# A change to a kernel

A Trainium2 kernel in raw Bass. Each change is traced through the code before it is run; then its result is given, and at the end why.

## The inputs

From the reference program:

~~~python
kernel_name = 'mk_xattn_ffn_d1_seqx_r4_d2e700'
~~~

The reference program's inputs, by name, type and shape:

~~~text
x: float32 [4, 512, 256]
ctx_1024: float32 [4, 64, 256]
L0_xattn_Wq: float32 [256, 256]
L0_xattn_bq: float32 [256]
L0_xattn_Wk: float32 [256, 256]
L0_xattn_bk: float32 [256]
L0_xattn_Wv: float32 [256, 256]
L0_xattn_bv: float32 [256]
L0_xattn_We: float32 [256, 256]
L0_xattn_be: float32 [256]
L0_ffn_router_w: float32 [256, 8]
L0_ffn_router_b: float32 [8]
L0_ffn_expert_up: float32 [8, 1024, 256]
L0_ffn_expert_down: float32 [8, 256, 1024]
~~~

## The kernel

This version passes the check below. Parts that the changes do not touch are left out, as marked.

~~~python
from contextlib import ExitStack
import concourse.bass as bass
from concourse import mybir
from concourse.alu_op_type import AluOpType as ALU
F32 = mybir.dt.float32
F32R = mybir.dt.float32r
BF16 = mybir.dt.bfloat16
I32 = mybir.dt.int32
U32 = mybir.dt.uint32
ACT = mybir.ActivationFunctionType
AX_X = mybir.AxisListType.X
P = 128
B, L, D = 4, 512, 256
S, H, HE = 64, 16, 16
NE, FF, TOPK = 8, 1024, 2
T = B * L
LT = L // P
NTOK = T // P
KD = D // P
KF = FF // P
MINT = 2
NT = T * TOPK // P + MINT * (NE - TOPK)
NTAB = NT + 3
EPS = 1e-5
SCALE = HE ** -0.5
XROW = D + NE
COLS = NTOK
MAPC = NE * COLS + 32
_at = 0
CONST = {}
for _name, _n in (("ident", P), ("iota", P), ("upper", P), ("ones", P), ("head", 8), ("densel", 2 * 32),
                  ("tile", 1), ("tile2", 1), ("step", COLS - 1), ("flip", NE), ("token", NTOK), ("spare", 1),
                  ("power", 16), ("expert", NE), ("sel", 8 * P), ("feat", KD * P)):
    CONST[_name] = (_at, _at + _n)
    _at += _n
NCONST = _at
EARLY = CONST["sel"][0]
def constants():
    import numpy as np
    c = np.zeros((P, NCONST), np.float32)
    p = np.arange(P)
    def part(name):
        a, b = CONST[name]
        return c[:, a:b]
    part("ident")[:] = np.eye(P)
    part("iota")[:] = np.arange(P)
    part("upper")[:] = p[:, None] < p[None, :]
    part("ones")[:] = 1
    part("head")[:] = p[:, None] // HE == np.arange(8)
    sel = part("sel").reshape(P, 8, P)
    feat = part("feat").reshape(P, KD, P)
    for r in range(32):
        for j in range(8):
            sel[r, j] = (r % H) == 2 * j + p // S
        head = 8 * (r // 2 % 2) + 2 * (r // 4 % 4) + r % 2
        for k in range(KD):
# ... lines 57 to 69 left out
def build(nc, x, ctx_t, ctx_t2, wq, wk, wv, we, bqk, bv, be, router_w, router_b, up, down, const, out, rows):
    with ExitStack() as ctx:
        def sb(name, shape, dt=F32):
            return ctx.enter_context(nc.sbuf_tensor(name, shape, dt))
        def ps(name, shape, dt=F32):
            return ctx.enter_context(nc.psum_tensor(name, shape, dt))
        def sem(name):
            return ctx.enter_context(nc.semaphore(name))
        cst = sb("cst", [P, NCONST])
        def c(name):
            a, b = CONST[name]
            return cst[:, a:b]
# ... lines 82 to 92 left out
        one_r = sb("one_r", [64, P], F32R)
        bias = sb("bias", [P, 2, KD])
        bv_b = sb("bv_b", [P, D])
        v_b = sb("v_b", [P, D])
        ctxT = sb("ctxT", [P, KD, B * S])
        ctxT2 = sb("ctxT2", [P, KD, B, 2 * S])
        kT_h, kT_l = sb("kT_h", [P, KD, B * S]), sb("kT_l", [P, KD, B * S])
        v_all = sb("v_all", [P, B, D])
        xall = sb("xall", [P, NTOK, D])
        stat1 = sb("stat1", [P, NTOK, 6])
        mv1 = sb("mv1", [P, NTOK, 2])
        var1 = sb("var1", [P, NTOK])
        rstd1 = sb("rstd1", [P, NTOK])
        xn = sb("xn", [P, LT, D])
        xnT_h, xnT_l = sb("xnT_h", [P, KD, L], F32R), sb("xnT_l", [P, KD, L], F32R)
        qk_h, qk_l = sb("qk_h", [P, 2, KD, L], F32R), sb("qk_l", [P, 2, KD, L], F32R)
        q_h, q_l = qk_h[:, 0, :, :], qk_l[:, 0, :, :]
        kbd_h, kbd_l = (part[:, 1, :, :].rearrange("p k (h s) -> p k h s", h=8) for part in (qk_h, qk_l))
        vbd = sb("vbd", [P, 8, 32])
        nmax = sb("nmax", [P, LT, H])
        nmx = sb("nmx", [P, LT, P])
        nmxT = sb("nmxT", [P, L], F32R)
        prob = sb("prob", [P, 4, L])
        wraw = prob
# ... lines 117 to 137 left out
        seen = sb("seen", [P, NE])
# ... lines 139 to 149 left out
        on = sb("on", [P, NE])
# ... lines 151 to 166 left out
        se = sb("se", [P, 4], I32)
        less_r, more_r = sb("less_r", [32, NE], F32R), sb("more_r", [32, NE], F32R)
        x_early = [part.rearrange("p (t n) -> p t n", t=2) for part in
                   (ctxT2[:, :, :, :].rearrange("p k b s -> p (k b s)")[:, 0:2 * XROW],
                    v_all[:, :, :].rearrange("p b n -> p (b n)")[:, 0:2 * XROW])]
        h_early = prob[:, :, :].rearrange("p i l -> p (i l)")
        he_h, he_l = (part[:, :, :, :].rearrange("p a k l -> p (a k l)") for part in (qk_h, qk_l))
        raw = xall[:, :, :].rearrange("p t d -> p (t d)")
        hbuf = raw01[:, 0, :]
        y = [x2T[:, n, :, :].rearrange("p k l -> p (k l)") for n in (0, 2)]
        osb = x2T[:, 1, :, :].rearrange("p k l -> p (k l)")
        xT_h, xT_l = xnT_h[:, 0, 0:D], xnT_l[:, 0, 0:D]
        hT_h = q_h[:, :, :].rearrange("p k l -> p (k l)")
        hT_l = q_l[:, :, :].rearrange("p k l -> p (k l)")
        bankM = ps("bankM", [P, 512])
        bankA = ps("bankA", [P, 2, 512])
        bankB0 = ps("bankB0", [P, 512])
        bankB1 = ps("bankB1", [P, 512])
        bankC = ps("bankC", [P, 3, 512])
        bankB = [bankB0, bankB1]
# ... lines 187 to 196 left out
        a_const, a_wsplit, a_k, a_v, a_xT, a_q, a_nmT, a_exp = (
            sem(n) for n in "a_const a_wsplit a_k a_v a_xT a_q a_nmT a_exp".split())
# ... lines 199 to 202 left out
        v_wsplit, v_k, v_stat1, v_var1, v_xn, v_xT, v_q, v_max = (
            sem(n) for n in "v_wsplit v_k v_stat1 v_var1 v_xn v_xT v_q v_max".split())
# ... lines 205 to 214 left out
        g_zero, g_kbd, g_vbd, g_rstd1, g_rstd2, g_rw, v_one, v_w01 = (
            sem(n) for n in "g_zero g_kbd g_vbd g_rstd1 g_rstd2 g_rw v_one v_w01".split())
        g_gi, g_si, a_be, v_be, g_vb = (
            sem(n) for n in "g_gi g_si a_be v_be g_vb".split())
        p_kv, p_xT, p_q, p_s, p_nmT, p_sT, p_av, p_denT = (
            sem(n) for n in "p_kv p_xT p_q p_s p_nmT p_sT p_av p_denT".split())
        p_rdT, p_bc, p_proj, p_x2T, p_lg, p_pos, p_map, p_lgT = (
            sem(n) for n in "p_rdT p_bc p_proj p_x2T p_lg p_pos p_map p_lgT".split())
        p_fin, p_tab, p_fxT, p_fhT, p_up, p_dn = (
            sem(n) for n in "p_fin p_tab p_fxT p_fhT p_up p_dn".split())
        block = ctx.enter_context(nc.Block())
        @block.sync
        def _(sp):
            x_t = x.rearrange("(t p) d -> p t d", p=P)
            sp.dma_start(xall[:, 0:LT, :], x_t[:, 0:LT, :]).then_inc(d_x0, 16)
            sp.dma_start(cst[:, 0:EARLY], const[:, 0:EARLY]).then_inc(d_const, 16)
            def rows_of(a):
                return a.rearrange("(k p) n -> p k n", p=P)
            def raw_w(n):
                return wraw[:, n, :].rearrange("p (k n) -> p k n", k=KD)
            sp.dma_start(raw_w(1), rows_of(wk)).then_inc(d_k, 16)
            sp.dma_start(ctxT[:, :, :], rows_of(ctx_t)).then_inc(d_k, 16)
            sp.dma_start(bias[:, :, :], bqk.rearrange("p (j k) -> p j k", k=KD)).then_inc(d_k, 16)
            sp.dma_start(raw_w(0), rows_of(wq)).then_inc(d_q, 16)
            sp.dma_start(xall[:, LT:NTOK, :], x_t[:, LT:NTOK, :]).then_inc(d_x, 16)
            sp.dma_start(raw_w(2), rows_of(wv)).then_inc(d_v, 16)
            sp.dma_start(ctxT2[:, :, :, :].rearrange("p k b s -> p k (b s)"), rows_of(ctx_t2)).then_inc(d_v, 16)
            sp.dma_start(raw_w(3), rows_of(we)).then_inc(d_we, 16)
            sp.dma_start(cst[:, EARLY:NCONST], const[:, EARLY:NCONST]).then_inc(d_sel, 16)
            sp.wait_ge(g_rw, 1)
            sp.dma_start(rw[:, :, 0:NE], rows_of(router_w)).then_inc(d_w, 16)
            sp.dma_start(bv_b[:, :], bv.rearrange("(a n) -> a n", a=1).broadcast_to([P, D])).then_inc(d_w, 16)
            sp.dma_start(be_b[:, :], be.rearrange("(a n) -> a n", a=1).broadcast_to([64, D])).then_inc(d_w, 16)
            sp.dma_start(rb[:, :], router_b.rearrange("(a n) -> a n", a=1).broadcast_to([P, NE])).then_inc(d_w, 16)
            sp.wait_ge(g_zero, 2)
            zeros = zero_r[:, :].bitcast(F32)
            zeros_d = zeros.rearrange("p (a n) -> p a n", a=1).broadcast_to([P, KD, P])
            sp.dma_start(rows[T:T + P, 0:D].rearrange("p (a n) -> p a n", a=KD), zeros_d).then_inc(d_zero, 16)
            sp.dma_start(rows[T:T + P, D:XROW], zeros[:, 0:NE]).then_inc(d_zero, 16)
            sp.dma_start(rows[T - L:T, :].rearrange("(p t) (a n) -> p (t a) n", p=P, n=88),
                         zeros[:, 0:88].rearrange("p (a n) -> p a n", a=1).broadcast_to([P, 3 * LT, 88])).then_inc(d_zero, 16)
            sp.dma_start(out[T:T + P, :].rearrange("p (a n) -> p a n", a=KD), zeros_d).then_inc(d_zero, 16)
            def load01(i):
                if not (isinstance(i, int) and i == 0):
                    sp.wait_ge(v_w01, 2 * i)
                sp.dma_start(raw01[:, 0, :], up[bass.ds(i, 1)].rearrange("a p n -> (a p) n")).then_inc(d_raw01, 16)
                sp.dma_start(raw01[:, 1, :], down[bass.ds(i, 1)].rearrange("a p n -> (a p) n")).then_inc(d_raw01, 16)
            def store(g):
                sp.wait_ge(v_x1, 2 * g + 2)
                sp.dma_start(out[bass.ds(g * L, L), :].rearrange("(t p) d -> p t d", p=P),
                             xall[:, bass.ds(g * LT, LT), :]).then_inc(d_x1, 16)
                sp.wait_ge(v_comb, g + 1)
                if isinstance(g, int) and g == B - 1:
                    for e in range(2):
                        sp.wait_ge(d_early[e], 32)
                sp.dma_start(rows[bass.ds(g * L, L), :].rearrange("(t p) d -> p t d", p=P),
                             xr[:, :, :]).then_inc(d_rows, 16)
            load01(0)
            with sp.Fori(1, B) as i:
                load01(i)
                store(i - 1)
            store(B - 1)
            sp.wait_ge(d_x1, 16 * B)
            for e in range(2, NE):
                for q in range(8):
                    if e > 2 and q % 2 == 0:
                        sp.wait_ge(v_wlo, 8 + 4 * (e - 3) + q // 2 + 1)
                    src = (up if q < 4 else down)[2 * e + q // 2 % 2]
                    sp.dma_start(raw[:, q * 512:(q + 1) * 512], src[:, (q % 2) * 512:(q % 2 + 1) * 512])\
                        .then_inc(d_rawu if q < 4 else d_rawd, 16)
        @block.gpsimd
        def _(pool):
# ... lines 287 to 291 left out
            g.memset(rdm[:, :, :], 0.0).then_inc(g_zero, 1)
            def rstd(out_, var_, n):
                return g.tensor_tensor(out_, var_, c("power")[:, 0:n], ALU.pow)
            def halves_rstd2(b):
                for n in range(2):
                    pool.wait_ge(v_var2, 2 * b + n + 1)
                    rstd(rstd2[:, 2 * n:2 * n + 2], var2[:, 2 * n:2 * n + 2], 2).then_inc(g_rstd2, 1)
            def key_blocks(b):
                pool.wait_ge(a_k, 2)
                pool.wait_ge(v_k, 2)
                if not (isinstance(b, int) and b == 0):
                    pool.wait_ge(p_sT, 8 * b)
                for part, src in ((kbd_h, kT_h), (kbd_l, kT_l)):
                    for k in range(KD):
                        cols = src[:, k, bass.ds(b * S, S)].rearrange("p (a s) -> p a s", a=1)
                        g.tensor_tensor(part[:, k, :, :], cols.broadcast_to([P, 8, S]),
                                        c("head").rearrange("p (h a) -> p h a", a=1).broadcast_to([P, 8, S]),
                                        ALU.mult).then_inc(g_kbd, 1)
            def value_blocks(b):
                pool.wait_ge(a_v, 2)
                if not (isinstance(b, int) and b == 0):
                    pool.wait_ge(p_av, 16 * b)
                g.tensor_tensor(v_b[:, :], v_all[:, bass.ds(b, 1), :].rearrange("p a n -> p (a n)"), bv_b[:, :], ALU.add)\
                    .then_inc(g_vb, 1)
                pool.wait_ge(g_vb, b + 1)
                g.tensor_tensor(vbd[:, :, :].rearrange("p j (h e) -> p j h e", h=2),
                                v_b[:, :].rearrange("p (j h e) -> p j h e", h=2, e=HE),
                                c("densel")[:, 0:2].rearrange("p (a h b) -> p a h b", a=1, b=1)
                                .broadcast_to([P, 8, 2, HE]), ALU.mult).then_inc(g_vbd, 1)
            pool.wait_ge(d_const, 16)
            pool.wait_ge(v_var1, 1)
# ... lines 323 to 329 left out
            def settle():
                g.tensor_tensor(prime[0:1, 2:3], prime[0:1, 3:4], prime[0:1, 3:4], ALU.add)
# ... lines 332 to 344 left out
            def add_early(e, t):
                pool.wait_ge(a_ye, 2 * e + t + 1)
                if e or t:
                    pool.wait_ge(d_add, 32 * e + 16 * t)
                g.indirect_dma_start(out, bass.IndirectOffsetOnAxis(se[:, 2 * e + t:2 * e + t + 1], 0),
                                     xn[:, 2 * e + t, :], None,
                                     bounds_check=T + P - 1, compute_op=ALU.add).then_inc(d_add, 16)
# ... lines 352 to 355 left out
            pool.wait_ge(d_rows, 16 * B)
            def gather(t, ring, nth, col=None):
                if col is None:
                    col = pool.value_load(tcol_i[:, bass.ds(t, 1)], min_val=0, max_val=MAPC - 1)
# ... lines 360 to 369 left out
            def add(t, n):
                col = pool.value_load(tcol_i[:, bass.ds(t, 1)], min_val=0, max_val=MAPC - 1)
                g.tensor_copy(idx_s[:, n:n + 1], slot[:, bass.ds(col, 1)]).then_inc(g_si, 1)
                pool.wait_ge(g_si, t + 1)
                pool.wait_ge(d_add, 16 * t + 64)
                pool.wait_ge(v_y, t + 1)
                settle()
                g.indirect_dma_start(out, bass.IndirectOffsetOnAxis(idx_s[:, n:n + 1], 0), y[n], None,
                                     bounds_check=T + P - 1, compute_op=ALU.add).then_inc(d_add, 16)
# ... lines 379 to 402 left out
        def _(act):
            a = nc.scalar
            def attention_constants():
                act.wait_ge(d_const, 16)
                a.activation(upper_bf[:, :], c("upper"), ACT.Identity).then_inc(a_const, 1)
                a.activation(ones_bf[:, :], c("ones"), ACT.Identity).then_inc(a_const, 1)
                act.wait_ge(d_sel, 16)
                a.activation(sel_r[:, :, :], c("sel").rearrange("p (j n) -> p j n", j=8), ACT.Identity)\
                    .then_inc(a_const, 1)
                a.activation(feat_r[:, :, :], c("feat").rearrange("p (j n) -> p j n", j=KD), ACT.Identity)\
                    .then_inc(a_const, 1)
            def weight_high(part, n):
                a.activation(part[:, :, :], wraw[:, n, :].rearrange("p (k n) -> p k n", k=KD), ACT.Identity)\
                    .then_inc(a_wsplit, 1)
            def keys():
                for k in range(KD):
                    act.wait_ge(p_kv, k + 1)
                    act.wait_ge(d_k, 48)
                    a.activation(kT_h[:, k, :].bitcast(F32R), bankC[:, k, 0:B * S], ACT.Identity, bias=bias[:, 1, k:k + 1])\
                        .then_inc(a_k, 1)
            def values(n):
                act.wait_ge(p_kv, 3 + n)
                a.activation(v_all[:, 2 * n:2 * n + 2, :].rearrange("p b d -> p (b d)"), bankA[:, n, :], ACT.Identity)\
                    .then_inc(a_v, 1)
            def x_high(b, n):
                bank = bankA[:, 1, :] if isinstance(b, int) and b == 0 and n else bankB1
                act.wait_ge(p_xT, 2 * b + n + 1)
                a.activation(xnT_h[:, :, n * 256:(n + 1) * 256].rearrange("p k (t l) -> p t k l", t=2),
                     bank[:, :].rearrange("p (t k l) -> p t k l", t=2, k=KD), ACT.Identity).then_inc(a_xT, 1)
            def q_high(b):
                for n, k in enumerate((1, 0)):
                    act.wait_ge(p_q, KD * b + n + 1)
                    a.activation(q_h[:, k, :], bankB[k][:, :], ACT.Identity, bias=bias[:, 0, k:k + 1])\
                        .then_inc(a_q, 1)
            def max_turn(b):
                act.wait_ge(p_nmT, b + 1)
                a.activation(nmxT[:, :], bankC[:, 2, :], ACT.Identity).then_inc(a_nmT, 1)
            def exps(b, js):
                for j in js:
                    act.wait_ge(p_sT, 8 * b + j + 1)
                    if j >= 4:
                        act.wait_ge(p_av, 16 * b + 2 * (j - 3))
                    elif not (isinstance(b, int) and b == 0):
                        act.wait_ge(p_av, 16 * b)
                    a.activation(prob[:, j % 4, :], bankC[:, j % 3, :], ACT.Exp, scale=SCALE).then_inc(a_exp, 1)
            def den_copy(b):
                act.wait_ge(p_av, 16 * b + 16)
                a.activation(den[:, :], bankB0[:, :], ACT.Identity).then_inc(a_den, 1)
            def av_copy(b, k):
                act.wait_ge(p_av, 16 * b + 8 * k + 8)
                a.activation(av[:, k, :], bankA[:, k, :], ACT.Identity).then_inc(a_av, 1)
            def rden_turn(b):
                act.wait_ge(p_rdT, b + 1)
                a.activation(rdT[:, :], bankA[:, 1, :], ACT.Identity).then_inc(a_rdT, 1)
            def att_high(b):
                for k in range(KD):
                    act.wait_ge(v_att, KD * b + k + 1)
                    a.activation(at_h[:, k, :], av[:, k, :], ACT.Identity).then_inc(a_at, 1)
            def x2_turn(b):
                for n in range(2):
                    act.wait_ge(p_x2T, 2 * b + n + 1)
                    a.activation(x2T[:, 2 * n:2 * n + 2, :, :].rearrange("p t k l -> p (t k l)"), bankA[:, n, :], ACT.Identity)\
                        .then_inc(a_x2T, 1)
            def logit_copy(b):
                act.wait_ge(p_lg, b + 1)
                a.activation(lgT[:, :], bankB0[:, 0:P], ACT.Identity).then_inc(a_lgT, 1)
            def router_exp(b):
                act.wait_ge(v_lg, 3 * b + 3)
                a.activation(ex[:, :, :], lgs[:, :, :], ACT.Exp).then_inc(a_ex, 1)
            def high01(i):
                act.wait_ge(d_raw01, 32 * (i + 1))
                a.activation(up_flat[:, 0, bass.ds(i, 1), :], raw01[:, 0:1, :], ACT.Identity).then_inc(a_w01, 1)
                a.activation(dn_flat[:, bass.ds(4 * i, 4), 0, :], raw01[:, 1, :].rearrange("p (c n) -> p c n", c=4), ACT.Identity)\
                    .then_inc(a_w01, 1)
            up_flat = up_w[:, :, :, :, :].rearrange("p h b k n -> p h (b k) n")
            dn_flat = dn_w[:, :, :, :, :].rearrange("p b k h n -> p (b k) h n")
            keys()
            act.wait_ge(d_q, 16)
            weight_high(wq_h, 0)
            x_high(0, 0)
            x_high(0, 1)
            q_high(0)
            values(0)
            attention_constants()
            act.wait_ge(d_we, 16)
            weight_high(we_h, 3)
            act.wait_ge(d_w, 64)
            a.activation(be_r[:, :], be_b[:, :], ACT.Identity).then_inc(a_be, 1)
            high01(0)
            values(1)
# ... lines 493 to 520 left out
            def x_high_early(e, bank):
                act.wait_ge(p_xe, e + 1)
                a.activation(xnT_h[:, e, :], bank, ACT.Identity).then_inc(a_xe, 1)
            def gelu_early(e, b):
                act.wait_ge(p_ue, 4 * e + b + 1)
                o = slice(b * 512, (b + 1) * 512)
                a.activation(he_h[:, o], bankC[:, b % 2, :], ACT.Gelu)
                a.activation(h_early[:, o], bankC[:, b % 2, :], ACT.Gelu).then_inc(a_ge, 1)
            def result_early(e):
                act.wait_ge(p_de, e + 1)
                for t in range(2):
                    a.activation(xn[:, 2 * e + t, :], bankC[:, 2, t * D:(t + 1) * D], ACT.Identity,
                                 scale=x_early[e][:, t, D + e:D + e + 1]).then_inc(a_ye, 1)
# ... lines 534 to 547 left out
            def x_high_f(t):
                act.wait_ge(p_fxT, t + 1)
                a.activation(xT_h, bankA[:, 0, 0:D], ACT.Identity).then_inc(a_fxT, 1)
            def h_high(t):
                for n in range(2):
                    act.wait_ge(p_fhT, 2 * t + n + 1)
                    a.activation(hT_h[:, n * 512:(n + 1) * 512], bankB[n][:, :], ACT.Identity).then_inc(a_fhT, 1)
            def gelu(t, n):
                act.wait_ge(p_up, 2 * t + n + 1)
                a.activation(hbuf[:, n * 512:(n + 1) * 512], bankC[:, n, :], ACT.Gelu).then_inc(a_gelu, 1)
            def low_part(t):
                act.wait_ge(p_dn, t + 1)
                act.wait_ge(v_gate, t + 1)
                a.activation(osb, bankC[:, 2, D:2 * D], ACT.Identity, scale=gate[:, bass.ds(t, 1)]).then_inc(a_osb, 1)
# ... lines 562 to 579 left out
            def tile(t):
                gelu(t, 0)
                x_high_f(t + 1)
                gelu(t, 1)
                split = act.value_load(split_i[:, bass.ds(t, 1)], min_val=2, max_val=127)
                sp_e, other, nraw = split // 16, 1 - split % 2, split // 2 % 8
                weights_high(sp_e, other, nraw, 0)
                low_part(t - 1)
                h_high(t)
                weights_high(sp_e, other, nraw, 1)
# ... lines 590 to 601 left out
        def _(dve):
# ... lines 603 to 611 left out
            def settle(n):
                v.memset(prime[:, n:n + 1], 0.0)
            def stats1(t0, n, tiles_per):
                for k in range(n):
                    v.bn_stats(stat1[:, t0 + k, :], xall[:, t0 + k, :]).then_inc(v_stat1, 1)
            def aggr1(t0, n, base):
                for k in range(n):
                    dve.wait_ge(v_stat1, base + k + 1)
                    v.bn_aggr(mv1[:, t0 + k, :], stat1[:, t0 + k, :]).then_inc(v_stat1, 1)
                dve.wait_ge(v_stat1, base + 2 * n)
                v.tensor_scalar(var1[:, t0:t0 + n], mv1[:, t0:t0 + n, 1], EPS, None, ALU.add).then_inc(v_var1, 1)
            def norm1(b):
                if isinstance(b, int) and b == 0:
                    dve.wait_ge(g_rstd1, 1)
                else:
                    dve.wait_ge(g_rstd1, 2)
                    dve.wait_ge(p_xT, 2 * b)
                for k in range(LT):
                    tt = b * LT + k
                    v.tensor_scalar(xn[:, k, :], xall[:, bass.ds(tt, 1), :].rearrange("p a d -> p (a d)"),
                                        mv1[:, bass.ds(tt, 1), 0], rstd1[:, bass.ds(tt, 1)],
                                        ALU.subtract, ALU.mult).then_inc(v_xn, 1)
            def x_low(b, n):
                bank = bankA[:, 1, :] if isinstance(b, int) and b == 0 and n else bankB1
                dve.wait_ge(a_xT, 2 * b + n + 1)
                o = slice(n * 256, (n + 1) * 256)
                v.tensor_tensor(xnT_l[:, :, o].rearrange("p k (t l) -> p t k l", t=2),
                                    bank[:, :].rearrange("p (t k l) -> p t k l", t=2, k=KD),
                                    xnT_h[:, :, o].bitcast(F32).rearrange("p k (t l) -> p t k l", t=2),
                                    ALU.subtract).then_inc(v_xT, 1)
            def q_low(b):
                for n, k in enumerate((1, 0)):
                    dve.wait_ge(a_q, KD * b + n + 1)
                    v.scalar_tensor_tensor(out=q_l[:, k, :], in0=bankB[k][:, :], scalar=bias[:, 0, k:k + 1],
                                               in1=q_h[:, k, :].bitcast(F32), op0=ALU.add, op1=ALU.subtract)\
                                                   .then_inc(v_q, 1)
            def maxima(b, t):
                for k in range(KD):
                    n = KD * t + k
                    dve.wait_ge(p_s, 8 * b + n + 1)
                    v.tensor_reduce(nmax[:, t, 8 * k:8 * k + 8],
                                        bankC[:, n % 3, :].rearrange("p (h s) -> p h s", h=8), AX_X, ALU.max,
                                        negate=True).then_inc(v_max, 1)
            def max_split(b):
                dve.wait_ge(v_max, 8 * b + 8)
                v.tensor_copy(nmx[:, :, 0:H].bitcast(F32R), nmax[:, :, :]).then_inc(v_nmh, 1)
                dve.wait_ge(v_nmh, b + 1)
                v.tensor_tensor(nmx[:, :, H:2 * H].bitcast(F32R), nmax[:, :, :], nmx[:, :, 0:H], ALU.subtract)\
                    .then_inc(v_nml, 1)
            def rden_split(b):
# ... lines 662 to 668 left out
                dve.wait_ge(v_rdh, b + 1)
                v.tensor_tensor(lo.bitcast(F32R), rden[:, :, :, :], hi, ALU.subtract).then_inc(v_rdl, 1)
            def att(b):
                for k in range(KD):
                    dve.wait_ge(a_av, KD * b + k + 1)
                    dve.wait_ge(p_bc, KD * b + k + 1)
                    v.tensor_tensor(av[:, k, :], bankA[:, k, :], av[:, k, :], ALU.mult).then_inc(v_att, 1)
            def att_low(b):
                for k in range(KD):
                    dve.wait_ge(a_at, KD * b + k + 1)
                    v.tensor_tensor(at_l[:, k, :], av[:, k, :], at_h[:, k, :].bitcast(F32), ALU.subtract)\
                        .then_inc(v_at, 1)
            def low01(i):
                dve.wait_ge(d_raw01, 32 * (i + 1))
                dve.wait_ge(a_w01, 2 * (i + 1))
                v.tensor_tensor(up_flat[:, 1, bass.ds(i, 1), :], raw01[:, 0:1, :],
                                up_flat[:, 0, bass.ds(i, 1), :].bitcast(F32), ALU.subtract).then_inc(v_w01, 1)
                v.tensor_tensor(dn_flat[:, bass.ds(4 * i, 4), 1, :],
                                raw01[:, 1, :].rearrange("p (c n) -> p c n", c=4),
                                dn_flat[:, bass.ds(4 * i, 4), 0, :].bitcast(F32), ALU.subtract).then_inc(v_w01, 1)
            up_flat = up_w[:, :, :, :, :].rearrange("p h b k n -> p h (b k) n")
            dn_flat = dn_w[:, :, :, :, :].rearrange("p b k h n -> p (b k) h n")
# ... lines 691 to 714 left out
            def bc3(ap, n):
                return ap.rearrange("p (q a) -> p q a", a=1).broadcast_to([P, ap.shape[1], n])
            def logits(b):
                dve.wait_ge(p_lgT, b + 1)
                v.tensor_tensor(lg[:, :, :], bankB0[:, P:2 * P].rearrange("p (t e) -> p t e", t=LT)[:, :, 0:NE],
                                    rb[:, :].rearrange("p (a e) -> p a e", a=1).broadcast_to([P, LT, NE]), ALU.add)\
                                        .then_inc(v_lg, 1)
                dve.wait_ge(v_lg, 3 * b + 1)
                v.tensor_reduce(lmax[:, :], lg[:, :, :], AX_X, ALU.max, negate=True).then_inc(v_lg, 1)
                dve.wait_ge(v_lg, 3 * b + 2)
                v.tensor_tensor(lgs[:, :, :], lg[:, :, :], bc3(lmax[:, :], NE), ALU.add).then_inc(v_lg, 1)
            def router(b):
# ... lines 727 to 750 left out
                dve.wait_ge(v_msum, b + 1)
                v.tensor_tensor(xr[:, :, D:XROW], pr[:, :, :], msum[:, :, :], ALU.mult).then_inc(v_comb, 1)
            def count(b):
                v.tensor_reduce(mtot[:, :], msum[:, :, :].rearrange("p t e -> p e t"), AX_X, ALU.add)\
                    .then_inc(v_mtot, 1)
                dve.wait_ge(v_mtot, b + 1)
                dve.wait_ge(p_pos, b + 1)
                v.tensor_tensor(seen[:, :], seen[:, :], mtot[:, :], ALU.add).then_inc(v_seen, 1)
                dve.wait_ge(v_seen, 2 * b + 3)
                v.tensor_copy(seen_bf[:, :], seen[:, :]).then_inc(v_seen, 1)
            def ranks(b, counts):
                dve.wait_ge(p_pos, b + 1)
                v.tensor_tensor(pk[:, :, :, :], mk[:, :, :, :],
                                    counts[:, 0:LT * NE].rearrange("p (a t e) -> p a t e", a=1, t=LT)
                                    .broadcast_to([P, TOPK, LT, NE]), ALU.mult).then_inc(v_pos, 1)
                dve.wait_ge(v_pos, 4 * b + 1)
                v.tensor_reduce(rank[:, :], pk[:, :, :, :].rearrange("p k t e -> p (k t) e"), AX_X, ALU.add)\
# ... lines 768 to 775 left out
                v.scalar_tensor_tensor(out=lrow[:, :], in0=ltile[:, :], scalar=-float(P), in1=rank[:, :],
                                           op0=ALU.mult, op1=ALU.add).then_inc(v_key, 1)
                v.scalar_tensor_tensor(out=key[:, :], in0=ef[:, :, :].rearrange("p k t -> p (k t)"),
                                           scalar=float(COLS), in1=ltile[:, :], op0=ALU.mult, op1=ALU.add)\
# ... lines 780 to 783 left out
                v.tensor_tensor(val[:, :].rearrange("p (k t) -> p k t", k=TOPK), tok,
                                    lrow[:, :].rearrange("p (k t) -> p k t", k=TOPK), ALU.subtract).then_inc(v_key, 1)
            def puts(b, half):
                dve.wait_ge(v_key, 3 * b + 3)
                for q in range(4 * half, 4 * half + 4):
                    dve.wait_ge(p_map, 8 * b + max(q - 3, 0) + 1)
                    v.tensor_scalar(hot[:, q % 4, :], c("iota"), lrow[:, q:q + 1], None, ALU.is_equal)\
                        .then_inc(v_hot, 1)
                    v.tensor_scalar(put[:, q % 4, :], c("iota"), key[:, q:q + 1], val[:, q:q + 1],
                                        ALU.is_equal, ALU.mult).then_inc(v_put, 1)
            dve.wait_ge(d_x0, 16)
            stats1(0, LT, LT)
            aggr1(0, LT, 0)
            norm1(0)
            for k in range(KD):
                dve.wait_ge(a_k, k + 1)
                v.scalar_tensor_tensor(out=kT_l[:, k, :].bitcast(F32R), in0=bankC[:, k, 0:B * S],
                                       scalar=bias[:, 1, k:k + 1], in1=kT_h[:, k, :],
                                       op0=ALU.add, op1=ALU.subtract).then_inc(v_k, 1)
            def weight_low(low, high, n):
                v.tensor_tensor(low[:, :, :], wraw[:, n, :].rearrange("p (k n) -> p k n", k=KD),
                                high[:, :, :].bitcast(F32), ALU.subtract).then_inc(v_wsplit, 1)
            dve.wait_ge(a_wsplit, 1)
            weight_low(wq_l, wq_h, 0)
            x_low(0, 0)
# ... lines 809 to 857 left out
            def x_low_early(e, bank):
                dve.wait_ge(a_xe, e + 1)
                v.tensor_tensor(xnT_l[:, e, :], bank, xnT_h[:, e, :].bitcast(F32), ALU.subtract).then_inc(v_xe, 1)
            def h_low_early(e, b):
                dve.wait_ge(a_ge, 4 * e + b + 1)
                o = slice(b * 512, (b + 1) * 512)
                v.tensor_tensor(he_l[:, o], h_early[:, o], he_h[:, o].bitcast(F32), ALU.subtract).then_inc(v_he, 1)
# ... lines 865 to 893 left out
            v.tensor_scalar(slot[:, NE * COLS:MAPC], c("iota")[:, 0:32], 0.0, c("spare"), ALU.mult, ALU.add)\
# ... lines 895 to 902 left out
            v.tensor_tensor_scan(tend[:, :], c("ones")[:, 0:NE], ntile[:, :], 0.0, ALU.mult, ALU.add)\
# ... lines 904 to 950 left out
            def x_low_f(t, ring, nth):
                e = 0 if isinstance(t, int) and t < MINT else dve.value_load(te_i[:, bass.ds(t, 1)], min_val=0, max_val=NE - 1)
                dve.wait_ge(d_gather[ring], 16 * (nth + 1))
                v.tensor_copy(gate[:, bass.ds(t, 1)], xr[:, ring, bass.ds(D + e, 1)]).then_inc(v_gate, 1)
                dve.wait_ge(a_fxT, t + 1)
                v.tensor_tensor(xT_l, bankA[:, 0, 0:D], xT_h.bitcast(F32), ALU.subtract).then_inc(v_fxT, 1)
            def h_low(t):
                for n in range(2):
                    dve.wait_ge(a_fhT, 2 * t + n + 1)
                    o = slice(n * 512, (n + 1) * 512)
                    v.tensor_tensor(hT_l[:, o], bankB[n][:, :], hT_h[:, o].bitcast(F32), ALU.subtract)\
                        .then_inc(v_fhT, 1)
            def result(t, n):
                dve.wait_ge(a_osb, t + 1)
                if not (isinstance(t, int) and t == 0):
                    dve.wait_ge(d_add, 16 * (t - 1) + 64)
                v.scalar_tensor_tensor(out=y[n], in0=bankC[:, 2, 0:D], scalar=gate[:, bass.ds(t, 1)],
                                           in1=osb, op0=ALU.mult, op1=ALU.add).then_inc(v_y, 1)
# ... lines 969 to 991 left out
            def tile(t, ring, nth):
                x_low_f(t + 1, ring, nth)
                split = dve.value_load(split_i[:, bass.ds(t, 1)], min_val=2, max_val=127)
                sp_e, other = split // 16, 1 - split % 2
                weights_low(sp_e, other, 0)
                result(t - 1, ring)
                h_low(t)
                weights_low(sp_e, other, 1)
# ... lines 1000 to 1011 left out
        def _(pe):
            mm = nc.tensor.matmul
            ident = c("ident")
            def three(out_, left_h, left_l, right_h, right_l, first, last):
                mm(out_, left_h, right_h, start=first, stop=False)
                mm(out_, left_h, right_l, start=False, stop=False)
                return mm(out_, left_l, right_h, start=False, stop=last)
            def keys():
                pe.wait_ge(d_k, 48)
                for k in range(KD):
                    for d in range(KD):
                        last = mm(bankC[:, k, 0:B * S], wraw[:, 1, d * D + k * P:d * D + (k + 1) * P], ctxT[:, d, :],
                                  start=(d == 0), stop=(d == KD - 1))
                    last.then_inc(p_kv, 1)
            def values_of_two(n):
                pe.wait_ge(d_v, 32)
                for h in range(2):
                    for d in range(KD):
                        last = mm(bankA[:, n, h * D:(h + 1) * D], ctxT2[:, d, 2 * n + h, :],
                                  wraw[:, 2, d * D:(d + 1) * D], start=(d == 0), stop=(d == KD - 1))
                last.then_inc(p_kv, 1)
# ... lines 1033 to 1053 left out
                    last.then_inc(p_q, 1)
            def scores(b, t):
                for k in range(KD):
                    n = KD * t + k
                    if n == 0:
                        pe.wait_ge(v_q, KD * b + 2)
                        pe.wait_ge(g_kbd, 4 * b + 4)
                    if n >= 3:
                        pe.wait_ge(v_max, 8 * b + n - 2)
                    o = slice(t * P, (t + 1) * P)
                    three(bankC[:, n % 3, :], q_h[:, k, o], q_l[:, k, o],
                          kbd_h[:, k, :, :].rearrange("p h s -> p (h s)"), kbd_l[:, k, :, :].rearrange("p h s -> p (h s)"),
                          True, True).then_inc(p_s, 1)
            def max_turn(b):
                pe.wait_ge(v_nml, b + 1)
                for t in range(LT):
                    last = nc.tensor.transpose(bankC[:, 2, t * P:(t + 1) * P], nmx[:, t, :], ident)
                last.then_inc(p_nmT, 1)
            def scores_turned(b, js):
                for j in js:
                    k, i = j // 4, j % 4
                    if j == 0:
                        pe.wait_ge(a_nmT, b + 1)
                        pe.wait_ge(a_const, 4)
                    if j >= 3:
                        pe.wait_ge(a_exp, 8 * b + j - 2)
                    kh = kbd_h[:, k, 2 * i:2 * i + 2, :].rearrange("p h s -> p (h s)")
                    kl = kbd_l[:, k, 2 * i:2 * i + 2, :].rearrange("p h s -> p (h s)")
                    three(bankC[:, j % 3, :], kh, kl, q_h[:, k, :], q_l[:, k, :], True, False)
                    mm(bankC[:, j % 3, :], sel_r[:, j, :], nmxT[:, :], start=False, stop=True).then_inc(p_sT, 1)
            def values(b, js):
                for j in js:
                    k, i = j // 4, j % 4
                    if j == 0:
                        pe.wait_ge(g_vbd, b + 1)
                        if not (isinstance(b, int) and b == 0):
                            pe.wait_ge(v_lg, 3 * (b - 1) + 1)
                    pe.wait_ge(a_exp, 8 * b + j + 1)
                    o = slice(32 * i, 32 * i + 32)
                    mm(bankA[o, k, :], vbd[:, j, :], prob[:, i, :], start=True, stop=True).then_inc(p_av, 1)
                    mm(bankB0[o, :], c("densel")[:, 32 * k:32 * k + 32], prob[:, i, :], start=(k == 0),
                       stop=(k == 1), skip_group_check=True).then_inc(p_av, 1)
            def den_turn(b):
                pe.wait_ge(a_den, b + 1)
                pe.wait_ge(a_av, KD * b + 1)
                for t in range(LT):
                    last = nc.tensor.transpose(bankA[:, 0, t * P:(t + 1) * P], den[:, t * P:(t + 1) * P], ident)
                last.then_inc(p_denT, 1)
            def rden_turn(b):
                pe.wait_ge(v_rdl, b + 1)
                pe.wait_ge(a_av, KD * b + 2)
                for t in range(LT):
                    last = nc.tensor.transpose(bankA[:, 1, t * P:(t + 1) * P], rdm[:, t, :], ident)
                last.then_inc(p_rdT, 1)
            def spread(b):
                pe.wait_ge(a_rdT, b + 1)
                pe.wait_ge(a_av, KD * b + 2)
                for k in range(KD):
                    mm(bankA[:, k, :], feat_r[:, k, :], rdT[:, :], start=True, stop=True).then_inc(p_bc, 1)
            def project_out(b):
                pe.wait_ge(v_be, 1)
# ... lines 1115 to 1125 left out
            def x2_turn(b):
                for n in range(2):
                    for t in range(2):
                        pe.wait_ge(v_xn2, LT * b + 2 * n + t + 1)
                        for k in range(KD):
                            o = (t * KD + k) * P
                            last = nc.tensor.transpose(bankA[:, n, o:o + P], xr[:, 2 * n + t, k * P:(k + 1) * P], ident)
                    last.then_inc(p_x2T, 1)
            def logits(b):
                pe.wait_ge(v_x1, 2 * b + 2)
                for k in range(KD):
                    for t in range(LT):
                        pe.wait_ge(a_x2T, 2 * b + t // 2 + 1)
                        last = mm(bankB0[32 * t:32 * t + 32, 0:P], rw[:, k, :], x2T[:, t, k, :],
                                  start=(k == 0), stop=(k == KD - 1), skip_group_check=True)
                last.then_inc(p_lg, 1)
            def logits_turn(b):
                pe.wait_ge(a_lgT, b + 1)
                nc.tensor.transpose(bankB0[:, P:2 * P], lgT[:, :], ident).then_inc(p_lgT, 1)
# ... lines 1145 to 1167 left out
            def slots(b, half):
                for q in range(4 * half, 4 * half + 4):
                    pe.wait_ge(v_hot, 8 * b + q + 1)
                    pe.wait_ge(v_put, 8 * b + q + 1)
                    mm(bankM[:, 0:P], hot[:, q % 4, :], put[:, q % 4, :], start=False, stop=False,
                       skip_group_check=True).then_inc(p_map, 1)
# ... lines 1174 to 1225 left out
            def x_turn_early(e, bank):
                pe.wait_ge(d_early[e], 32)
                for k in range(KD):
                    for t in range(2):
                        o = (2 * k + t) * P
                        last = nc.tensor.transpose(bank[:, o:o + P], x_early[e][:, t, k * P:(k + 1) * P], ident)
                last.then_inc(p_xe, 1)
# ... lines 1233 to 1287 left out
            def x_turn_f(t, ring, nth):
                pe.wait_ge(d_gather[ring], 16 * (nth + 1))
                for k in range(KD):
                    last = nc.tensor.transpose(bankA[:, 0, k * P:(k + 1) * P], xr[:, ring, k * P:(k + 1) * P], ident)
                last.then_inc(p_fxT, 1)
            def h_turn(t):
                for n in range(2):
                    pe.wait_ge(a_gelu, 2 * t + n + 1)
                    for m in range(4):
                        o = (4 * n + m) * P
                        last = nc.tensor.transpose(bankB[n][:, m * P:(m + 1) * P], hbuf[:, o:o + P], ident)
                    last.then_inc(p_fhT, 1)
# ... lines 1300 to 1310 left out
            def down_product(t, par):
                for m in range(KF):
                    if m % 4 == 0:
                        pe.wait_ge(v_fhT, 2 * t + m // 4 + 1)
                    o = slice(m * P, (m + 1) * P)
                    wd = dn_w[:, bass.ds(par, 1), m, :, :].rearrange("p a h n -> p (a h n)")
                    mm(bankC[:, 2, :], hT_h[:, o], wd, start=(m == 0), stop=False)
                    last = mm(bankC[:, 2, 0:D], hT_l[:, o], wd[:, 0:D], start=False, stop=(m == KF - 1))
                last.then_inc(p_dn, 1)
# ... lines 1320 to 1330 left out
            def tile(t, ring, nth):
                word = pe.value_load(w_i[:, bass.ds(t + 1, 1)], min_val=0, max_val=4 * NE - 1)
                x_turn_f(t + 1, ring, nth)
                down_product(t - 1, word % 2)
                h_turn(t)
                return word
            def next_up(t, word):
                pe.wait_ge(v_wlo, 4 * (word // 4) + 4)
                up_product(t, word // 2 % 2)
            def last_down(t):
                par = pe.value_load(tpar_i[:, bass.ds(t, 1)], min_val=0, max_val=1)
                down_product(t, par)
# ... lines 1343 to 1358 left out
def kernel(**inputs):
# ... lines 1360 to 1380 left out
    args = [nc.dram_tensor(k, v_.shape, mybir.dt.from_np(v_.dtype), kind="ExternalInput").ap()
            for k, v_ in arrays.items()]
    out = nc.dram_tensor("out", (T + P, D), F32, kind="ExternalOutput").ap()
    rows = nc.dram_tensor("rows", (T + P, XROW), F32, kind="Internal").ap()
# ... lines 1385 to 1388 left out
~~~

## The check

Each version is built for the chip and then run in the instruction-level simulator with its race detector on. The run must end, and the outputs must be finite and agree with the reference within bounds. A version can fail by a data race, a semaphore race, a deadlock, NaN or inf, wrong values, a read of memory that it has not written, or a refusal by the build. The simulator fills memory that was never written with NaN and refuses most reads of bytes that still belong to an earlier tile.

## Change 1, to the kernel above

~~~diff
--- before.py
+++ after.py
@@ -28,7 +28,7 @@
 MAPC = NE * COLS + 32
 _at = 0
 CONST = {}
-for _name, _n in (("ident", P), ("iota", P), ("upper", P), ("ones", P), ("head", 8), ("densel", 2 * 32),
+for _name, _n in (("ident", P), ("iota", P), ("upper", P), ("ones", P), ("head", 8), ("head4", 4), ("densel", 2 * 32),
                   ("tile", 1), ("tile2", 1), ("step", COLS - 1), ("flip", NE), ("token", NTOK), ("spare", 1),
                   ("power", 16), ("expert", NE), ("sel", 8 * P), ("feat", KD * P)):
     CONST[_name] = (_at, _at + _n)
@@ -47,6 +47,7 @@
     part("upper")[:] = p[:, None] < p[None, :]
     part("ones")[:] = 1
     part("head")[:] = p[:, None] // HE == np.arange(8)
+    part("head4")[:] = p[:, None] % 64 // HE == np.arange(4)
     sel = part("sel").reshape(P, 8, P)
     feat = part("feat").reshape(P, KD, P)
     for r in range(32):
@@ -96,7 +97,7 @@
         v_b = sb("v_b", [P, D])
         ctxT = sb("ctxT", [P, KD, B * S])
         ctxT2 = sb("ctxT2", [P, KD, B, 2 * S])
-        kT_h, kT_l = sb("kT_h", [P, KD, B * S]), sb("kT_l", [P, KD, B * S])
+        kT_h, kT_l = sb("kT_h", [P, 4, B * S]), sb("kT_l", [P, KD, B * S])
         v_all = sb("v_all", [P, B, D])
         xall = sb("xall", [P, NTOK, D])
         stat1 = sb("stat1", [P, NTOK, 6])
@@ -105,9 +106,10 @@
         rstd1 = sb("rstd1", [P, NTOK])
         xn = sb("xn", [P, LT, D])
         xnT_h, xnT_l = sb("xnT_h", [P, KD, L], F32R), sb("xnT_l", [P, KD, L], F32R)
-        qk_h, qk_l = sb("qk_h", [P, 2, KD, L], F32R), sb("qk_l", [P, 2, KD, L], F32R)
-        q_h, q_l = qk_h[:, 0, :, :], qk_l[:, 0, :, :]
-        kbd_h, kbd_l = (part[:, 1, :, :].rearrange("p k (h s) -> p k h s", h=8) for part in (qk_h, qk_l))
+        qk_h, qk_l = sb("qk_h", [P, 4, L], F32R), sb("qk_l", [P, 4, L], F32R)
+        qs = qk_h
+        ks = qk_l[:, 0:2, :].rearrange("p a (k h s) -> p (a k) h s", k=2, h=4)
+        kl = qk_l[:, 2:4, :].rearrange("p k (h s) -> p k h s", h=8)
         vbd = sb("vbd", [P, 8, 32])
         nmax = sb("nmax", [P, LT, H])
         nmx = sb("nmx", [P, LT, P])
@@ -170,14 +172,14 @@
                    (ctxT2[:, :, :, :].rearrange("p k b s -> p (k b s)")[:, 0:2 * XROW],
                     v_all[:, :, :].rearrange("p b n -> p (b n)")[:, 0:2 * XROW])]
         h_early = prob[:, :, :].rearrange("p i l -> p (i l)")
-        he_h, he_l = (part[:, :, :, :].rearrange("p a k l -> p (a k l)") for part in (qk_h, qk_l))
+        he_h, he_l = (part[:, :, :].rearrange("p a l -> p (a l)") for part in (qk_h, qk_l))
         raw = xall[:, :, :].rearrange("p t d -> p (t d)")
         hbuf = raw01[:, 0, :]
         y = [x2T[:, n, :, :].rearrange("p k l -> p (k l)") for n in (0, 2)]
         osb = x2T[:, 1, :, :].rearrange("p k l -> p (k l)")
         xT_h, xT_l = xnT_h[:, 0, 0:D], xnT_l[:, 0, 0:D]
-        hT_h = q_h[:, :, :].rearrange("p k l -> p (k l)")
-        hT_l = q_l[:, :, :].rearrange("p k l -> p (k l)")
+        hT_h = qk_h[:, 0:2, :].rearrange("p k l -> p (k l)")
+        hT_l = qk_l[:, 0:2, :].rearrange("p k l -> p (k l)")
         bankM = ps("bankM", [P, 512])
         bankA = ps("bankA", [P, 2, 512])
         bankB0 = ps("bankB0", [P, 512])
@@ -222,6 +224,7 @@
             sem(n) for n in "p_rdT p_bc p_proj p_x2T p_lg p_pos p_map p_lgT".split())
         p_fin, p_tab, p_fxT, p_fhT, p_up, p_dn = (
             sem(n) for n in "p_fin p_tab p_fxT p_fhT p_up p_dn".split())
+        LOW, HIGH = slice(0, 64), slice(64, P)
         block = ctx.enter_context(nc.Block())
         @block.sync
         def _(sp):
@@ -297,15 +300,17 @@
                     pool.wait_ge(v_var2, 2 * b + n + 1)
                     rstd(rstd2[:, 2 * n:2 * n + 2], var2[:, 2 * n:2 * n + 2], 2).then_inc(g_rstd2, 1)
             def key_blocks(b):
-                pool.wait_ge(a_k, 2)
-                pool.wait_ge(v_k, 2)
+                pool.wait_ge(a_k, 8)
+                pool.wait_ge(v_k, 4)
                 if not (isinstance(b, int) and b == 0):
                     pool.wait_ge(p_sT, 8 * b)
-                for part, src in ((kbd_h, kT_h), (kbd_l, kT_l)):
-                    for k in range(KD):
-                        cols = src[:, k, bass.ds(b * S, S)].rearrange("p (a s) -> p a s", a=1)
-                        g.tensor_tensor(part[:, k, :, :], cols.broadcast_to([P, 8, S]),
-                                        c("head").rearrange("p (h a) -> p h a", a=1).broadcast_to([P, 8, S]),
+                for k in range(KD):
+                    for dst, src, mask, n in ((ks[:, 2 * k], kT_h[:, 2 * k, :], c("head4"), 4),
+                                              (ks[:, 2 * k + 1], kT_h[:, 2 * k + 1, :], c("head4"), 4),
+                                              (kl[:, k], kT_l[:, k, :], c("head"), 8)):
+                        cols = src[:, bass.ds(b * S, S)].rearrange("p (a s) -> p a s", a=1)
+                        g.tensor_tensor(dst, cols.broadcast_to([P, n, S]),
+                                        mask.rearrange("p (h a) -> p h a", a=1).broadcast_to([P, n, S]),
                                         ALU.mult).then_inc(g_kbd, 1)
             def value_blocks(b):
                 pool.wait_ge(a_v, 2)
@@ -418,8 +423,15 @@
                 for k in range(KD):
                     act.wait_ge(p_kv, k + 1)
                     act.wait_ge(d_k, 48)
-                    a.activation(kT_h[:, k, :].bitcast(F32R), bankC[:, k, 0:B * S], ACT.Identity, bias=bias[:, 1, k:k + 1])\
-                        .then_inc(a_k, 1)
+                    for half, rows in enumerate((LOW, HIGH)):
+                        a.activation(kT_h[rows, 2 * k + half, :].bitcast(F32R), bankC[rows, k, 0:B * S], ACT.Identity,
+                                     bias=bias[rows, 1, k:k + 1]).then_inc(a_k, 1)
+            def keys_twice():
+                for k in range(KD):
+                    for half, (rows, others) in enumerate(((LOW, HIGH), (HIGH, LOW))):
+                        act.wait_ge(a_k, 2 * k + half + 1)
+                        a.activation(kT_h[others, 2 * k + half, :].bitcast(F32R), kT_h[rows, 2 * k + half, :], ACT.Identity)\
+                            .then_inc(a_k, 1)
             def values(n):
                 act.wait_ge(p_kv, 3 + n)
                 a.activation(v_all[:, 2 * n:2 * n + 2, :].rearrange("p b d -> p (b d)"), bankA[:, n, :], ACT.Identity)\
@@ -432,7 +444,8 @@
             def q_high(b):
                 for n, k in enumerate((1, 0)):
                     act.wait_ge(p_q, KD * b + n + 1)
-                    a.activation(q_h[:, k, :], bankB[k][:, :], ACT.Identity, bias=bias[:, 0, k:k + 1])\
+                    a.activation(qs[LOW, 2 * k, :], bankB[k][LOW, :], ACT.Identity, bias=bias[LOW, 0, k:k + 1])
+                    a.activation(qs[HIGH, 2 * k + 1, :], bankB[k][HIGH, :], ACT.Identity, bias=bias[HIGH, 0, k:k + 1])\
                         .then_inc(a_q, 1)
             def max_turn(b):
                 act.wait_ge(p_nmT, b + 1)
@@ -481,6 +494,7 @@
             weight_high(wq_h, 0)
             x_high(0, 0)
             x_high(0, 1)
+            keys_twice()
             q_high(0)
             values(0)
             attention_constants()
@@ -642,9 +656,11 @@
             def q_low(b):
                 for n, k in enumerate((1, 0)):
                     dve.wait_ge(a_q, KD * b + n + 1)
-                    v.scalar_tensor_tensor(out=q_l[:, k, :], in0=bankB[k][:, :], scalar=bias[:, 0, k:k + 1],
-                                               in1=q_h[:, k, :].bitcast(F32), op0=ALU.add, op1=ALU.subtract)\
-                                                   .then_inc(v_q, 1)
+                    v.scalar_tensor_tensor(out=qs[HIGH, 2 * k, :], in0=bankB[k][LOW, :], scalar=bias[LOW, 0, k:k + 1],
+                                           in1=qs[LOW, 2 * k, :].bitcast(F32), op0=ALU.add, op1=ALU.subtract)
+                    v.scalar_tensor_tensor(out=qs[LOW, 2 * k + 1, :], in0=bankB[k][HIGH, :], scalar=bias[HIGH, 0, k:k + 1],
+                                           in1=qs[HIGH, 2 * k + 1, :].bitcast(F32), op0=ALU.add, op1=ALU.subtract)\
+                                               .then_inc(v_q, 1)
             def maxima(b, t):
                 for k in range(KD):
                     n = KD * t + k
@@ -796,10 +812,11 @@
             aggr1(0, LT, 0)
             norm1(0)
             for k in range(KD):
-                dve.wait_ge(a_k, k + 1)
-                v.scalar_tensor_tensor(out=kT_l[:, k, :].bitcast(F32R), in0=bankC[:, k, 0:B * S],
-                                       scalar=bias[:, 1, k:k + 1], in1=kT_h[:, k, :],
-                                       op0=ALU.add, op1=ALU.subtract).then_inc(v_k, 1)
+                for half, rows in enumerate((LOW, HIGH)):
+                    dve.wait_ge(a_k, 2 * k + half + 1)
+                    v.scalar_tensor_tensor(out=kT_l[rows, k, :].bitcast(F32R), in0=bankC[rows, k, 0:B * S],
+                                           scalar=bias[rows, 1, k:k + 1], in1=kT_h[rows, 2 * k + half, :],
+                                           op0=ALU.add, op1=ALU.subtract).then_inc(v_k, 1)
             def weight_low(low, high, n):
                 v.tensor_tensor(low[:, :, :], wraw[:, n, :].rearrange("p (k n) -> p k n", k=KD),
                                 high[:, :, :].bitcast(F32), ALU.subtract).then_inc(v_wsplit, 1)
@@ -1057,13 +1074,18 @@
                     n = KD * t + k
                     if n == 0:
                         pe.wait_ge(v_q, KD * b + 2)
-                        pe.wait_ge(g_kbd, 4 * b + 4)
+                        pe.wait_ge(g_kbd, 6 * b + 6)
                     if n >= 3:
                         pe.wait_ge(v_max, 8 * b + n - 2)
                     o = slice(t * P, (t + 1) * P)
-                    three(bankC[:, n % 3, :], q_h[:, k, o], q_l[:, k, o],
-                          kbd_h[:, k, :, :].rearrange("p h s -> p (h s)"), kbd_l[:, k, :, :].rearrange("p h s -> p (h s)"),
-                          True, True).then_inc(p_s, 1)
+                    for half in range(2):
+                        out_ = bankC[:, n % 3, half * 4 * S:(half + 1) * 4 * S]
+                        mm(out_, qs[:, 2 * k + half, o], ks[:, 2 * k + half, :, :].rearrange("p h s -> p (h s)"),
+                           start=True, stop=False)
+                        last = mm(out_, qs[:, 2 * k + half, o],
+                                  kl[:, k, 4 * half:4 * half + 4, :].rearrange("p h s -> p (h s)"),
+                                  start=False, stop=True)
+                    last.then_inc(p_s, 1)
             def max_turn(b):
                 pe.wait_ge(v_nml, b + 1)
                 for t in range(LT):
@@ -1077,9 +1099,11 @@
                         pe.wait_ge(a_const, 4)
                     if j >= 3:
                         pe.wait_ge(a_exp, 8 * b + j - 2)
-                    kh = kbd_h[:, k, 2 * i:2 * i + 2, :].rearrange("p h s -> p (h s)")
-                    kl = kbd_l[:, k, 2 * i:2 * i + 2, :].rearrange("p h s -> p (h s)")
-                    three(bankC[:, j % 3, :], kh, kl, q_h[:, k, :], q_l[:, k, :], True, False)
+                    g, heads = 2 * k + i // 2, slice(2 * (i % 2), 2 * (i % 2) + 2)
+                    mm(bankC[:, j % 3, :], ks[:, g, heads, :].rearrange("p h s -> p (h s)"), qs[:, g, :],
+                       start=True, stop=False)
+                    mm(bankC[:, j % 3, :], kl[:, k, 2 * i:2 * i + 2, :].rearrange("p h s -> p (h s)"), qs[:, g, :],
+                       start=False, stop=False)
                     mm(bankC[:, j % 3, :], sel_r[:, j, :], nmxT[:, :], start=False, stop=True).then_inc(p_sT, 1)
             def values(b, js):
                 for j in js:
~~~

### Trace

1. The hunks, in order.
 - `CONST` gains `("head4", 4)` before `densel`; `constants()` fills it.
 - `kT_h` grows from [P,2,256] to [P,4,256].
 - `qk_h`, `qk_l` become [P,4,512]. `qs` is all of `qk_h`; `ks` is [P,4,4,64] in `qk_l[:,0:2]`; `kl` is [P,2,8,64] in `qk_l[:,2:4]`.
 - `he_*` and `hT_*` are re-expressed; `LOW` and `HIGH` are new.
 - `key_blocks`: waits `a_k` 8 and `v_k` 4, six products per batch.
 - ACT: `keys` split by half, new `keys_twice` and its call, `q_high` split.
 - DVE: `q_low` and the `kT_l` loop split by half.
 - PE: `scores` writes two 256-column halves of bankC; `scores_turned` uses `ks`, `kl`, `qs`; the `g_kbd` wait is `6 * b + 6`.

2. Constants. `ident`, `iota`, `upper`, `ones` take 0:512, `head` 512:520, `head4` 520:524. Later offsets, `EARLY` and `NCONST` come from the same loop, so they move together. `head4` lies below `EARLY`, in the `d_const` load, and pool runs `pool.wait_ge(d_const, 16)`. `p[:, None] % 64 // HE` gives 0..3 on rows 0..63 and again on 64..127.

3. Views. `qk_h` and `qk_l` keep 2048 words per partition, so `he_h` and `he_l` name the same 2048 words as before. `hT_h` and `hT_l` are the first 1024 words, as `[:, 0]` was. In `ks`, word a*512 + k*256 makes group 2a+k at 256 times the group, so `(a k)` merges. Growth is 2048 + 16 bytes per partition; the total cannot be formed from the printed lines.

4. Does the arithmetic still give the three products? For half 0 of chunk k, `qs[:, 2k]` holds high q of features 0..63 on LOW and, through `q_low`, their low q on HIGH. `kT_h[LOW, 2k]` is high k of those features and `keys_twice` copies it to HIGH. The `ks` product is thus (qh + ql)·kh. `kl[:, k, 0:4]` is masked by `p // HE == h`: nonzero on rows 0..63 only, where `qs[:, 2k]` holds qh. For half 1, `qs[HIGH, 2k+1]` is qh, LOW is ql, and `kl[:, k, 4:8]` is nonzero on rows 64..127 only. The terms match those of `three`. 

5. Head order. `scores` half 0 fills columns 0:256 (heads 0..3), half 1 256:512, so `maxima` reads eight heads in the old order. In `scores_turned`, j=0: k=0, i=0, g=0, heads 0:2. For j=3: g=1, local heads 2:4, `kl` heads 6:8. For j=6: k=1, i=2, g=3, local 0:2, `kl` 4:6. For j=7: g=3, 2:4, 6:8. Shapes are 128 stationary columns and 512 moving columns.

6. Does the second `start=True` in one bank damage half 0? The Trainium skill's PSUM page says it clears the written bits of the bank, not the data. Half 0 has issued both its matmuls before half 1 starts, and no later matmul adds to columns 0:256. The columns are disjoint, so the half-0 sums stand.

7. `a_k` counts. `keys` posts 1..4 for (k, half) = (0,0), (0,1), (1,0), (1,1); `keys_twice` posts 5..8. DVE waits 1, 2, 3, 4. Could a copy's increment stand in for a key's? All increments come from ACT, which the skill states is strict FIFO, and the copies sit after all four in its queue. `keys_twice` waits 1..4 on increments already ahead of it. Pool's 8 needs every one. `v_k` totals 4.

8. Deadlock from the later `a_k`? The copies follow `x_high(0, 1)`, which needs `p_xT` 2, hence `norm1(0)` and `g_rstd1`. Pool prints `pool.wait_ge(v_var1, 1)` first; the lines after it (323 to 329) are left out, so the place of the first `rstd` relative to `key_blocks(0)` is unseen. DVE's stats and PE's keys need nothing from `key_blocks`. `q_high(0)` follows the copies, and they wait only on earlier ACT work. No printed cycle appears.

9. PSUM reads. With `a_k` at 1, DVE may read bankC bank 0 LOW while ACT reads bank 0 HIGH. Is that a collision? LOW is quadrants 0 and 1, HIGH is 2 and 3. The skill's PSUM page measures different quadrants of one bank as clean and sets the hazard at bank × quadrant. On the same quadrants DVE waits for ACT: half 1 waits 2, and k=1 waits 3 and 4. The first `scores` write to bankC needs `g_kbd` 6, behind `v_k` 4 and `a_k` 8, so both readers are finished.

10. `q_high` increments only on its second instruction. Is the LOW write covered when `q_low` reads it? The first activation is ahead in ACT's FIFO, so the later increment stands behind it. Likewise the first `q_low` instruction is ahead of the one posting `v_q` on VectorE's FIFO. Neighbours: the first reads `qs[LOW, 2k]` and writes `qs[HIGH, 2k]`; the second reads `qs[HIGH, 2k+1]` and writes `qs[LOW, 2k+1]`. No byte written by one is read by the other, so the warned same-engine read-after-write does not arise. `keys_twice` does read what ACT wrote, and waits on `a_k` for it.

11. Operands. In `q_low`, in0 is PSUM from partition 0 (or 64), and scalar and in1 are SBUF from the same partition, so the start-partition check on SBUF inputs is met and there are not two SBUF tensor inputs. The output begins in another quadrant; the VectorE model tracks output quadrant separately from input, which admits it. For the ACT copy across halves the Trainium skill does not say; starts 0 and 64 are quadrant starts. PE operands are F32R throughout: `qs`, `ks` and `kl` are F32R tensors written as such.

12. Reuse. `key_blocks(b)` waits `p_sT` 8b, by which PE has finished the reads of `ks` and `kl`. `g_kbd` gives 6, 12, 18, 24 against `6 * b + 6`. `q_high(b)` waits `p_q`, from `project_q`, left out in part; its increments of `a_q` stay two per batch. The writes to `qs[HIGH]` by DVE follow that same wait. The first readers find every part of `qs`, `kT_h`, `ks` and `kl` written.

13. Names. `rows` in `keys` and `keys_twice` is local there; on DVE it becomes local to that engine's function, where no printed line uses the DRAM tensor. `kl` in `scores_turned` is no longer assigned, so it resolves to the outer view. `g` there is local and PE has no engine alias of that name.

14. Weighing. No fault is found. The riskiest new access is DVE's read of bankC LOW beside ACT's read of HIGH; the row split `bankC[rows, k, 0:B * S]` with `dve.wait_ge(a_k, 2 * k + half + 1)` closes it. A residual doubt is the cross-half copy and the unseen lines. The forecast is a pass.

Verdict before the run: it passes the check (chance of passing: 82 in 100).

### Result

The version passed the check. It also gave the right result on a Trainium2 chip.

## Why change 1 passed

A near version failed with a data race:

~~~text
RaceCondition: Serialization hazard (Pool instruction with Q7 core 0 reading SBUF partitions 64-79 then Pool instruction with Q7 core 4 reading SBUF partitions 64-79): the earlier instruction is Pool instruction #15 and engine Pool is only synchronized with Pool instructions through #11 when the current instruction issues; two Q7 cores both reading, or both writing, the same 16 SBUF partitions at the same time can corrupt data and hang the Pool engine (seen on trn2 hardware). Make the Pool engine wait for the earlier instruction's completion before it issues the current one.
Earlier instruction:
[cut]
~~~

From that version to this one (the hunks that bear on the fault; 5 others are left out):

~~~diff
--- before.py
+++ after.py
@@ -47,5 +47,6 @@
     part("upper")[:] = p[:, None] < p[None, :]
     part("ones")[:] = 1
-    part("head")[:, 0:4] = p[:, None] % 64 // HE == np.arange(4)
+    part("head")[:] = p[:, None] // HE == np.arange(8)
+    part("head4")[:] = p[:, None] % 64 // HE == np.arange(4)
     sel = part("sel").reshape(P, 8, P)
     feat = part("feat").reshape(P, KD, P)
@@ -97,5 +98,5 @@
         ctxT = sb("ctxT", [P, KD, B * S])
         ctxT2 = sb("ctxT2", [P, KD, B, 2 * S])
-        kT_h, kT_l = sb("kT_h", [P, KD, B * S]), sb("kT_l", [P, KD, B * S])
+        kT_h, kT_l = sb("kT_h", [P, 4, B * S]), sb("kT_l", [P, KD, B * S])
         v_all = sb("v_all", [P, B, D])
         xall = sb("xall", [P, NTOK, D])
@@ -300,19 +301,16 @@
                     rstd(rstd2[:, 2 * n:2 * n + 2], var2[:, 2 * n:2 * n + 2], 2).then_inc(g_rstd2, 1)
             def key_blocks(b):
-                pool.wait_ge(a_k, 2)
-                pool.wait_ge(v_k, 2)
+                pool.wait_ge(a_k, 8)
+                pool.wait_ge(v_k, 4)
                 if not (isinstance(b, int) and b == 0):
                     pool.wait_ge(p_sT, 8 * b)
-                mask = c("head")[:, 0:4].rearrange("p (h a) -> p h a", a=1)
-                def spread_heads(part, rows, src, from_rows, k):
-                    cols = src[from_rows, k, bass.ds(b * S, S)].rearrange("p (a s) -> p a s", a=1)
-                    n = cols.shape[0]
-                    return g.tensor_tensor(part[rows], cols.broadcast_to([n, 4, S]),
-                                           mask[from_rows].broadcast_to([n, 4, S]), ALU.mult)
                 for k in range(KD):
-                    for half in range(2):
-                        for rows in (LOW, HIGH):
-                            spread_heads(ks[:, 2 * k + half], rows, kT_h, (LOW, HIGH)[half], k)
-                    spread_heads(kl[:, k], slice(0, P), kT_l, slice(0, P), k).then_inc(g_kbd, 1)
+                    for dst, src, mask, n in ((ks[:, 2 * k], kT_h[:, 2 * k, :], c("head4"), 4),
+                                              (ks[:, 2 * k + 1], kT_h[:, 2 * k + 1, :], c("head4"), 4),
+                                              (kl[:, k], kT_l[:, k, :], c("head"), 8)):
+                        cols = src[:, bass.ds(b * S, S)].rearrange("p (a s) -> p a s", a=1)
+                        g.tensor_tensor(dst, cols.broadcast_to([P, n, S]),
+                                        mask.rearrange("p (h a) -> p h a", a=1).broadcast_to([P, n, S]),
+                                        ALU.mult).then_inc(g_kbd, 1)
             def value_blocks(b):
                 pool.wait_ge(a_v, 2)
@@ -426,6 +424,13 @@
                     act.wait_ge(p_kv, k + 1)
                     act.wait_ge(d_k, 48)
-                    a.activation(kT_h[:, k, :].bitcast(F32R), bankC[:, k, 0:B * S], ACT.Identity, bias=bias[:, 1, k:k + 1])\
-                        .then_inc(a_k, 1)
+                    for half, rows in enumerate((LOW, HIGH)):
+                        a.activation(kT_h[rows, 2 * k + half, :].bitcast(F32R), bankC[rows, k, 0:B * S], ACT.Identity,
+                                     bias=bias[rows, 1, k:k + 1]).then_inc(a_k, 1)
+            def keys_twice():
+                for k in range(KD):
+                    for half, (rows, others) in enumerate(((LOW, HIGH), (HIGH, LOW))):
+                        act.wait_ge(a_k, 2 * k + half + 1)
+                        a.activation(kT_h[others, 2 * k + half, :].bitcast(F32R), kT_h[rows, 2 * k + half, :], ACT.Identity)\
+                            .then_inc(a_k, 1)
             def values(n):
                 act.wait_ge(p_kv, 3 + n)
@@ -490,4 +495,5 @@
             x_high(0, 0)
             x_high(0, 1)
+            keys_twice()
             q_high(0)
             values(0)
~~~

The riskiest place is Pool's `key_blocks`. Each `ks` group needs the keys of one 64-row half on both halves.

The near version moved them inside Pool: `cols = src[from_rows, k, bass.ds(b * S, S)]` with `(LOW, HIGH)[half]`, four 64-row products per chunk. It then ran a 128-row product for `kl`, and nothing waited between the five.

The message states the rule: two Q7 cores may not both read, or both write, the same 16 partitions unless Pool waits between them. Cores count from the operand's start partition, so a product reading `HIGH` has core 0 on partitions 64-79, while one over all 128 rows has core 4 there. The printed part of the message names no source lines; the pair is likely a `half` 1 product and the `kl` product after it.

This version crosses halves on ScalarE instead. `keys_twice` copies `kT_h[rows, 2 * k + half, :]` to `kT_h[others, 2 * k + half, :]`, and Pool waits `pool.wait_ge(a_k, 8)`. All six products per batch then take `src[:, bass.ds(b * S, S)]`, a full mask and a full `dst`, so every operand starts at partition 0 and core k always has the same 16 partitions. `head4` makes this possible, since it repeats its pattern on both halves.

The trace in hindsight. Steps 4, 7 and 12 carry the pass: the three products survive, `a_k` reaches 8 only after the copies, and `g_kbd` meets `6 * b + 6`.

The gap is an omission: no step asks which Q7 core touches which partitions in the six unsynchronised Pool products, the place where the near version failed. Step 14 names the DVE and ACT reads of bankC as riskiest instead.

Step 8 leans on left-out Pool lines 323 to 329 and step 12 on `project_q`, both said openly. The chip's right result settles the doubt about the cross-half ScalarE copy, for this kernel; the simulator pass shows no deadlock in the unseen Pool order.

To carry over. When a change gives consecutive Pool compute instructions operands on partition slices, map each operand's Q7 cores from its start partition, and check that no two cores read, or write, the same 16 partitions without a wait between the instructions.
